# A change to a kernel

A Trainium2 kernel in raw Bass. Each change is traced through the code before it is run; then its result is given, and at the end why.

## The inputs

From the reference program:

~~~python
kernel_name = 'mk_flamingo_gated_d2_seqx_r4_8be546'
~~~

The reference program's inputs, by name, type and shape:

~~~text
x: float32 [4, 512, 256]
ctx_1024: float32 [4, 512, 256]
mask_BxS2_bf1: bool [4, 512]
g_xattn: float32 [2]
g_ffn: float32 [2]
L0_xattn_Wq: float32 [256, 256]
L0_xattn_bq: float32 [256]
L0_xattn_Wk: float32 [256, 256]
L0_xattn_bk: float32 [256]
L0_xattn_Wv: float32 [256, 256]
L0_xattn_bv: float32 [256]
L0_xattn_Wp: float32 [256, 256]
L0_xattn_bp: float32 [256]
L0_ffn_gate_w: float32 [8, 256]
L0_ffn_lb_bias: float32 [8]
L0_ffn_expert_gate_w: float32 [8, 128, 256]
L0_ffn_expert_up_w: float32 [8, 128, 256]
L0_ffn_expert_down_w: float32 [8, 256, 128]
L0_ffn_shared_gate_w: float32 [256, 256]
L0_ffn_shared_up_w: float32 [256, 256]
L0_ffn_shared_down_w: float32 [256, 256]
L1_xattn_w_sim: float32 [768]
L1_xattn_b_sim: float32 [1]
L1_xattn_W_qv: float32 [1024, 256]
L1_xattn_b_qv: float32 [256]
L1_ffn_w_gate: float32 [1024, 256]
L1_ffn_w_up: float32 [1024, 256]
L1_ffn_w_down: float32 [256, 1024]
~~~

## The kernel

This version passes the check below. Parts that the changes do not touch are left out, as marked.

~~~python
from contextlib import ExitStack
import concourse.bass as bass
from concourse import mybir
from concourse.alu_op_type import AluOpType as ALU
ACT = mybir.ActivationFunctionType
F32 = mybir.dt.float32
F32R = mybir.dt.float32r
BF16 = mybir.dt.bfloat16
F16 = mybir.dt.float16
U8 = mybir.dt.uint8
U16 = mybir.dt.uint16
AX_X = mybir.AxisListType.X
ds = bass.ds
P = 128
B = 4
S = 512
D = 256
DC = D // P
QT = S // P
T = B * QT
H = 16
HD = D // H
G = 4
NG = H // G
STEPS = B * NG
E = 8
I = 128
# ... lines 28 to 37 left out
ROWS = 4 * HD
MAX_ROW, MASK_ROW = 3 * HD, 3 * HD + 2
# ... lines 40 to 46 left out
def wait(eng, sem, value):
    if not isinstance(value, int) or value > 0:
        eng.wait_ge(sem, value)
# ... lines 50 to 73 left out
def row_statistics(nc, sb, sem, per, tag):
# ... lines 75 to 82 left out
    def vector(dve, i, tiles):
        own = slice(*tiles)
# ... lines 85 to 89 left out
        dve.tensor_tensor(tmp[:, 0, own], st[:, own, 1], st[:, own, 4], ALU.subtract)
        dve.tensor_tensor(tmp[:, 1, own], st[:, own, 1], st[:, own, 4], ALU.add)
        dve.tensor_tensor(tmp[:, 2, own], st[:, own, 2], st[:, own, 5], ALU.add).then_inc(chain, 1)
        dve.wait_ge(chain, steps + 1)
        dve.tensor_tensor(tmp[:, 3, own], tmp[:, 0, own], tmp[:, 0, own], ALU.mult)
        dve.tensor_scalar(mean[:, own], tmp[:, 1, own], 0.5, None, ALU.mult).then_inc(chain, 1)
        dve.wait_ge(chain, steps + 2)
        dve.tensor_scalar(tmp[:, 0, own], tmp[:, 3, own], 0.25, EPS, ALU.mult, ALU.add).then_inc(chain, 1)
        dve.wait_ge(chain, steps + 3)
        dve.scalar_tensor_tensor(out=tmp[:, 1, own], in0=tmp[:, 2, own], scalar=1.0 / D, in1=tmp[:, 0, own],
                                 op0=ALU.mult, op1=ALU.add).then_inc(var_ready, 1)
    def pool(pool_, i, tiles):
        own = slice(*tiles)
# ... lines 103 to 106 left out
        pool_.tensor_tensor(rstd[:, own], tmp[:, 1, own], power[:, own], ALU.pow).then_inc(rstd_ready, 1)
# ... lines 108 to 114 left out
def batch_statistics(pool, per, norm, b):
    st, tmp, steps = per["st"], norm["tmp"], norm["steps"]
    own = slice(b * QT, (b + 1) * QT)
# ... lines 118 to 122 left out
    pool.tensor_tensor(tmp[:, 0, own], st[:, own, 1], st[:, own, 4], ALU.subtract)
    pool.tensor_tensor(tmp[:, 1, own], st[:, own, 1], st[:, own, 4], ALU.add)
    pool.tensor_tensor(tmp[:, 2, own], st[:, own, 2], st[:, own, 5], ALU.add).then_inc(steps, 1)
    pool.wait_ge(steps, ready + 1)
    pool.tensor_tensor(tmp[:, 3, own], tmp[:, 0, own], tmp[:, 0, own], ALU.mult)
    pool.tensor_scalar(tmp[:, 4, own], tmp[:, 1, own], -0.5, None, ALU.mult)
    pool.tensor_scalar(tmp[:, 5, own], tmp[:, 2, own], 1.0 / D, None, ALU.mult).then_inc(steps, 1)
    pool.wait_ge(steps, ready + 2)
    pool.tensor_scalar(tmp[:, 6, own], tmp[:, 3, own], 0.25, EPS, ALU.mult, ALU.add).then_inc(steps, 1)
    pool.wait_ge(steps, ready + 3)
    pool.tensor_tensor(tmp[:, 7, own], tmp[:, 5, own], tmp[:, 6, own], ALU.add).then_inc(steps, 1)
    pool.wait_ge(steps, ready + 4)
    pool.tensor_tensor(tmp[:, 8, own], tmp[:, 7, own], norm["power"][:, 0:QT], ALU.pow).then_inc(steps, 1)
    pool.wait_ge(steps, ready + 5)
def normalise_batch(pool, per, norm, b):
# ... lines 138 to 140 left out
    for t in tiles:
        last = pool.tensor_scalar(norm["tile"](t), x_sb[:, t, :], 1.0, tmp[:, 4, t:t + 1], ALU.mult, ALU.add)
    last.then_inc(norm["centred"], 1)
    pool.wait_ge(norm["centred"], b + 1)
    for t in tiles:
        last = pool.tensor_scalar(norm["tile"](t), norm["tile"](t), tmp[:, 8, t:t + 1], 0.0, ALU.mult, ALU.add)
    last.then_inc(norm["normed"], 1)
def phase_prepare(nc, a, per, qs, ks, va):
    x_sb, c32 = per["x"], per["c32"]
    id32 = c32[:, C_ID:C_ID + P]
    cos = c32[:, C_COS:C_SIN].rearrange("p (q d) -> p q d", q=QT)
    sin = c32[:, C_SIN:C_TRI].rearrange("p (q d) -> p q d", q=QT)
    with ExitStack() as ctx:
        sb = lambda n, s, d: ctx.enter_context(nc.sbuf_tensor(n, s, d))
        ps = lambda n, s, d: ctx.enter_context(nc.psum_tensor(n, s, d))
        sem = lambda n: ctx.enter_context(nc.semaphore(n))
# ... lines 157 to 165 left out
        stack = sb("stack", [P, 2, 2, H, ROWS], F32)
# ... lines 167 to 181 left out
        va_v = va[:, :, :].rearrange("p s (k j d) -> p s k j d", k=QT, j=G)
# ... lines 183 to 204 left out
        def _(dve):
# ... lines 206 to 210 left out
            dve.tensor_scalar(mbias[:, :], per["mask"][:, :], BIG, -BIG, ALU.mult, ALU.add).then_inc(mask_done, 1)
            dve.wait_ge(mask_done, 2)
            for k in range(QT):
                m = per["mask"][:, k:T:QT].rearrange("p (b g j) -> p b g j", g=1, j=1)
                vm = va_v[:, :, k, :, HD].rearrange("p (b g) j -> p b g j", b=B)
                dve.tensor_copy(vm, m.broadcast_to([P, B, NG, G]))
# ... lines 217 to 224 left out
            def projections(n, u):
# ... lines 226 to 228 left out
                dve.tensor_tensor(qkb[:, u, H:2 * H, :], by_head(ps_kv[u][:, 0, :]), by_head(bqk[:, D:2 * D]), ALU.add)
                out = va_v[:, ds((n // QT) * NG, NG), ds(n % QT, 1), :, 0:HD].rearrange("p g k j d -> p (g k) j d")
                heads = lambda v: v.rearrange("p (g j d) -> p g j d", g=NG, j=G)
                dve.tensor_tensor(out, heads(ps_kv[u][:, 1, :]), heads(bv[:, :]), ALU.add).then_inc(kv_copied, 1)
                dve.wait_ge(proj_done, n + 1)
                dve.tensor_tensor(qkb[:, u, 0:H, :], by_head(ps_q[:, :]), by_head(bqk[:, 0:D]), ALU.add)\
                   .then_inc(q_copied, 1)
            def rotated(n, u):
                dve.wait_ge(rope_parts, n + 1)
                dve.tensor_tensor(qkr[:, u, :, :], qkr[:, u, :, :], rope2[:, :, :], ALU.add).then_inc(roped, 1)
            def low(n, u):
# ... lines 240 to 246 left out
            def step(n, u):
# ... lines 248 to 255 left out
                if live(n - 2):
                    low(n - 2, u)
# ... lines 258 to 269 left out
        def _(act):
            def high(n, u):
# ... lines 272 to 275 left out
                act.copy(slots(u, 0)[:, :, Q_HIGH, :].bitcast(F32R), of(0))
                act.copy(slots(u, 1)[:, :, K_HIGH, :].bitcast(F32R), of(H)).then_inc(high_done, 1)
            def stack_keep(n):
                for i in range(4):
                    act.wait_ge(stackT_done, 4 * n + i + 1)
                    at = (n // QT) * (H // 2) + 4 * (i % 2)
                    act.copy((ks if i // 2 else qs)[:, ds(at, 4), ds((n % QT) * P, P)], ps_st[i][:, :, :])\
                       .then_inc(stack_kept, 1)
            def step(n, u):
                if live(n - 1):
                    high(n - 1, 1 - u)
                if live(n - 3):
                    stack_keep(n - 3)
            act.dma_start(per["gates_raw"][:, :], a["gates"].to_broadcast([P, 4])).then_inc(gates, 16)
            act.dma_start(c32[:, :], a["c32"]).then_inc(consts, 16)
            act.dma_start(per["c16"][:, :].bitcast(U16), a["c16"]).then_inc(consts, 16)
            act.dma_start(per["mask_u8"][:, :], a["mask"]).then_inc(masks, 16)
            act.dma_start(bqk[:, :], a["bqk"].to_broadcast([P, 2 * D])).then_inc(weights, 16)
            act.dma_start(bv[:, :], a["bv"].to_broadcast([P, D])).then_inc(weights, 16)
            act.wait_ge(gates, 16)
            act.activation(per["gates"][:, :], per["gates_raw"][:, :], ACT.Tanh)
            schedule(act, step)
        @block.gpsimd
        def _(pool):
            pool.memset(stack[:, :, :, :, 3 * HD:ROWS], 0.0).then_inc(preset_step, 1)
            pool.wait_ge(preset_step, 1)
            pool.memset(stack[:, :, 0, :, MASK_ROW:MASK_ROW + 1], 1.0)
            pool.memset(stack[:, :, 1, :, MAX_ROW:MAX_ROW + 2], 1.0).then_inc(preset, 1)
            ln_pool(pool, 0, (0, QT))
            pool.wait_ge(consts, 16 * 2)
            def rope(n, u):
                pool.wait_ge(q_copied, n + 1)
                wait(pool, high_done, n - 1)
                wait(pool, low_done, n - 1)
                c = cos[:, ds(n % QT, 1), :].broadcast_to([P, 2 * H, HD])
                s = sin[:, ds(n % QT, 1), :]
                lo, hi = slice(0, HD // 2), slice(HD // 2, HD)
                pool.tensor_tensor(qkr[:, u, :, :], qkb[:, u, :, :], c, ALU.mult)
                wait(pool, roped, n)
                pool.tensor_tensor(rope2[:, :, lo], qkb[:, u, :, hi], s[:, :, lo].broadcast_to([P, 2 * H, HD // 2]),
                                   ALU.mult)
                pool.tensor_tensor(rope2[:, :, hi], qkb[:, u, :, lo], s[:, :, hi].broadcast_to([P, 2 * H, HD // 2]),
                                   ALU.mult).then_inc(rope_parts, 1)
            def step(n, u):
                if live(n):
                    rope(n, u)
                if isinstance(n, int) and n == 1:
                    ln_pool(pool, 1, (QT, T))
            schedule(pool, step)
        @block.tensor
        def _(pe):
            def stack_transposes(n, u):
                pe.wait_ge(low_done, n + 1)
                for i in range(4):
                    wait(pe, stack_kept, 4 * (n - 1) + i + 1)
                    for p in range(4):
                        pair = 4 * (i % 2) + p
                        last = pe.transpose(ps_st[i][:, p, :], stack[:, u, i // 2, 2 * pair:2 * pair + 2, :]
                                            .rearrange("p h r -> p (h r)"), id32)
                    last.then_inc(stackT_done, 1)
            def x_transposes(n, u):
                pe.wait_ge(xn_ready, n + 1)
                wait(pe, xT_copied, n)
                for c in range(DC):
                    last = pe.transpose(ps_T[:, c, :], xn[:, c * P:(c + 1) * P], id32)
                last.then_inc(xT_done, 1)
            def projections(n, u):
                wait(pe, kv_copied, n - 1)
                pe.wait_ge(ctx_in[u], (n // 2 + 1) * 16)
                for c in range(DC):
                    last = pe.matmul(ps_kv[u][:, :, :], ctxT[:, u, c, :], wkv[:, c, :, :], start=(c == 0),
                                     stop=(c == DC - 1))
                last.then_inc(kv_done, 1)
                pe.wait_ge(xT_copied, n + 1)
                wait(pe, q_copied, n)
                for c in range(DC):
                    last = pe.matmul(ps_q[:, :], xnT[:, u, c, :], wq[:, c, :], start=(c == 0), stop=(c == DC - 1))
                last.then_inc(proj_done, 1)
            def step(n, u):
                if live(n + 1):
                    x_transposes(n + 1, 1 - u)
                if live(n):
                    projections(n, u)
                if live(n - 3):
                    stack_transposes(n - 3, 1 - u)
            pe.wait_ge(consts, 16 * 2)
            x_transposes(0, 0)
# ... lines 363 to 372 stand in the diff
        sb = lambda n, s, d: ctx.enter_context(nc.sbuf_tensor(n, s, d))
        ps = lambda n, s, d: ctx.enter_context(nc.psum_tensor(n, s, d))
        sem = lambda n: ctx.enter_context(nc.semaphore(n))
# ... lines 376 to 383 stand in the diff
        ps_f = [ps(f"ps_f{i}", [P, 2, S], F32) for i in range(2)]
# ... lines 385 to 391 stand in the diff
        block = ctx.enter_context(nc.Block())
        rows = lambda i: slice(ROWS * i, ROWS * (i + 1))
        @block.sync
        def _(sp):
            sp.dma_start(bp[:, :], a["bp"].to_broadcast([P, D])).then_inc(bp_in, 16)
        @block.tensor
        def _(pe):
            def first_scores(n):
                wait(pe, used, n - 1)
                f, i = divmod(n, UNITS)
                qt, pair = divmod(i, 2)
                for h in range(2):
# ... lines 404 to 424 stand in the diff
                    pe.wait_ge(v_ready, s + 1)
                    wait(pe, o_copied, s)
                for j in range(G):
                    last = pe.matmul(ps_o[HPAD * j:HPAD * (j + 1), :], vst[:, s % 2, kt, HPAD * j:HPAD * (j + 1)],
                                     prob[:, kt % 2, j, :], start=(kt == 0), stop=(kt == QT - 1))
# ... lines 430 to 449 stand in the diff
                    elif s:
                        values(s - 1, QT - 1)
            values(STEPS - 1, QT - 1)
        @block.vector
        def _(dve):
            for n in range(UNITS * STEPS):
                f, i = divmod(n, UNITS)
                qt, pair = divmod(i, 2)
                if i == 0:
                    wait(dve, mt_ready, f - 1)
                dve.wait_ge(filled, n + 1)
                dve.tensor_reduce(mx[:, f % 2, qt, 2 * pair:2 * pair + 2], ps_f[n % 2][:, :, :], AX_X,
                                  ALU.max).then_inc(used, 1)
# ... lines 463 to 484 stand in the diff
                                 va[:, ds(s, 1), :].rearrange("p o (k d) -> p (o k) d", d=HD + 1)).then_inc(v_ready, 1)
            def bias(t):
                wait(pool, gated_done, 2 * t)
                pool.tensor_tensor(gated[:, :], bp[:, :], coef[:, ds(t, 1)].broadcast_to([P, D]), ALU.mult)\
                    .then_inc(gated_done, 1)
                pool.wait_ge(gated_done, 2 * t + 1)
                xs = per["x"][:, ds(t, 1), :].rearrange("p o d -> p (o d)")
                pool.tensor_tensor(xs, xs, gated[:, :], ALU.add).then_inc(gated_done, 1)
            pool.wait_ge(mt_preset, 1)
            stage_values(0, 0)
            stage_values(1, 1)
            pool.tensor_tensor(coef[:, :], per["mask"][:, :], per["gates"][:, 0:1].broadcast_to([P, T]), ALU.mult)\
                .then_inc(coef_done, 1)
# ... lines 498 to 534 stand in the diff
                    if kt == 0 and s:
                        sums_out(s - 1)
            sums_out(STEPS - 1)
def phase_project(nc, a, per, norm, qs, loads):
    x_sb, st = per["x"], per["st"]
    id32 = per["c32"][:, C_ID:C_ID + P]
    o32 = qs[:, :, :].rearrange("p h s -> p (h s)").bitcast(F32).rearrange("p (s c) -> p s c", s=STEPS)
    with ExitStack() as ctx:
        sb = lambda n, s, d: ctx.enter_context(nc.sbuf_tensor(n, s, d))
        ps = lambda n, s, d: ctx.enter_context(nc.psum_tensor(n, s, d))
        sem = lambda n: ctx.enter_context(nc.semaphore(n))
        wp = sb("wp", [P, DC, D], F32)
        stage = sb("stage", [P, 2, S], F32)
        recip = sb("recip", [P, NG, QT, G], F32)
        on = sb("on", [P, QT, D], F32)
        onT = sb("onT", [P, DC, S], F32)
        coef = per["coef"]
        ps_t = [ps(f"ps_t{i}", [P, QT, G, HPAD], F32) for i in range(2)]
        ps_o = [ps(f"ps_oT{i}", [P, DC, 2 * P], F32) for i in range(2)]
        ps_y = [ps(f"ps_y{i}", [P, 2, D], F32) for i in range(2)]
        wp_in, staged, t_done, r_done, on_done = (sem("wp_in"), sem("staged"), sem("t_done"),
                                                         sem("r_done"), sem("on_done"))
        oT_done, oT_ready, y_done, y_used = sem("oT_done"), sem("oT_ready"), sem("y_done"), sem("y_used")
        block = ctx.enter_context(nc.Block())
        @block.sync
        def _(sp):
            sp.dma_start(wp[:, :, :], a["wp"]).then_inc(wp_in, 16)
            for dst, src, arrived in loads:
                sp.dma_start(dst, src).then_inc(arrived, 16)
        @block.scalar
        def _(act):
            def stage_sums(s, u):
                wait(act, t_done, s - 1)
                act.copy(stage[:, u, :], o32[:, ds(s, 1), 0:S].rearrange("p o c -> p (o c)")).then_inc(staged, 1)
            def transposed(b):
                for i in range(2):
                    act.wait_ge(oT_done, b * 2 + i + 1)
                    last = act.copy(onT[:, :, i * 2 * P:(i + 1) * 2 * P], ps_o[i][:, :, :])
                last.then_inc(oT_ready, 1)
            for g in range(NG):
                stage_sums(g, g % 2)
            stage_sums(NG, 0)
            stage_sums(NG + 1, 1)
            transposed(0)
            with act.Fori(1, B - 1) as b:
                stage_sums(b * NG + 2, 0)
                stage_sums(b * NG + 3, 1)
                stage_sums(b * NG + 4, 0)
                stage_sums(b * NG + 5, 1)
                transposed(b)
            stage_sums(STEPS - 2, 0)
            stage_sums(STEPS - 1, 1)
            transposed(B - 1)
        @block.tensor
        def _(pe):
            def sums(b, g):
                s = b * NG + g
                pe.wait_ge(staged, s + 1)
                wait(pe, on_done, s - 1)
                for qt in range(QT):
                    last = pe.transpose(ps_t[g % 2][:, qt, :, :].rearrange("p j c -> p (j c)"),
                                        stage[:, g % 2, qt * P:(qt + 1) * P], id32)
                last.then_inc(t_done, 1)
            def transposes(b):
                pe.wait_ge(on_done, (b + 1) * NG)
                for qt in range(QT):
                    for c in range(DC):
                        last = pe.transpose(ps_o[qt // 2][:, c, (qt % 2) * P:(qt % 2 + 1) * P],
                                            on[:, qt, c * P:(c + 1) * P], id32)
                    if qt % 2:
                        last.then_inc(oT_done, 1)
            def project(b):
                pe.wait_ge(oT_ready, b + 1)
                for qt in range(QT):
                    wait(pe, y_used, b * 2 - 1 + qt // 2)
                    for c in range(DC):
                        last = pe.matmul(ps_y[qt // 2][:, qt % 2, :], onT[:, c, qt * P:(qt + 1) * P], wp[:, c, :],
                                         start=(c == 0), stop=(c == DC - 1))
                    if qt % 2:
                        last.then_inc(y_done, 1)
# ... lines 615 to 633 left out
        def _(dve):
            def normalise(b, g):
# ... lines 636 to 640 left out
                dve.tensor_tensor(on[:, :, g * G * HD:(g + 1) * G * HD].rearrange("p q (j d) -> p q j d", d=HD),
                                  ps_t[g % 2][:, :, :, 0:HD],
                                  recip[:, g, :, :].rearrange("p q (j o) -> p q j o", o=1)
                                  .broadcast_to([P, QT, G, HD]), ALU.mult).then_inc(on_done, 1)
            def residual(b):
                for h in range(2):
                    k = b * 2 + h
                    dve.wait_ge(y_done, k + 1)
                    for q in range(2):
                        xs = x_sb[:, ds(b * QT + 2 * h + q, 1), :].rearrange("p o d -> p (o d)")
                        last = dve.scalar_tensor_tensor(out=xs, in0=ps_y[h][:, q, :],
                                                        scalar=coef[:, ds(b * QT + 2 * h + q, 1)],
                                                        in1=xs, op0=ALU.mult, op1=ALU.add)
# ... lines 654 to 666 left out
def phase_experts(nc, a, per, norm, next_norm, xT_all, scratch, x_parts, w_parts, nselT, up, down, w32, wjunk,
                  wabs, up_in, w32_in):
    x_sb, c32, c16 = per["x"], per["c32"], per["c16"]
    id32 = c32[:, C_ID:C_ID + P]
    id16 = c16[:, B_ID:B_ID + P]
    order = list(range(E, NX)) + list(range(E))
    with ExitStack() as ctx:
        sb = lambda n, s, d: ctx.enter_context(nc.sbuf_tensor(n, s, d))
        ps = lambda n, s, d: ctx.enter_context(nc.psum_tensor(n, s, d))
        sem = lambda n: ctx.enter_context(nc.semaphore(n))
        sg, h = carve(scratch, [(2, S), (2, S)])
        lgT = sb("lgT", [P, S], F32)
# ... lines 679 to 694 left out
        both = sb("both", [P, 2, E, T], F32)
# ... lines 696 to 699 left out
        ps_g = [ps(f"ps_g{i}", [P, S], F32) for i in range(2)]
        ps_u = [ps(f"ps_u{i}", [P, S], F32) for i in range(2)]
        ps_y = [ps(f"ps_yE{i}", [P, 2, D], F32) for i in range(2)]
        ps_x = [ps(f"ps_xE{i}", [P, S], F32) for i in range(2)]
# ... lines 704 to 749 left out
        def _(pe):
            def transposes(b):
                for i in range(2):
                    k = 2 * b + i
                    wait(pe, kept, k - 1)
                    for q in range(2):
                        for c in range(DC):
                            last = pe.transpose(ps_T[i][:, c, q * P:(q + 1) * P],
                                                norm["tile"](b * QT + 2 * i + q)[:, c * P:(c + 1) * P], id32)
                    last.then_inc(xT_done, 1)
            def gate_up(c, k):
                e, u = order[k], k % 2
                cols = ds(c * S, S)
# ... lines 763 to 789 left out
            for c in range(DC):
                for b in range(B):
                    last = pe.matmul(ps_lgT[HPAD * b:HPAD * (b + 1), :], gw[:, c, :], xT_all[:, c, b * S:(b + 1) * S],
# ... lines 793 to 795 left out
            for q in range(QT):
                last = pe.transpose(ps_lg[:, q, :], lgT[:, q * P:(q + 1) * P], id32)
# ... lines 798 to 835 left out
        def _(act):
            def keep(k):
                act.wait_ge(xT_done, k + 1)
                act.copy(xT_all[:, :, k * 2 * P:(k + 1) * 2 * P], ps_T[k % 2]).then_inc(kept, 1)
            def high_x(c):
# ... lines 841 to 843 left out
                act.activation(xp[:, c, 0], xT_all[:, :, c * S:(c + 1) * S], ACT.Copy, scale=XS)\
# ... lines 845 to 884 left out
        def _(dve):
# ... lines 886 to 895 left out
            def weight_scales(i):
                own = lambda row: wmax[:, row, halves[i], :]
                dve.wait_ge(wmax_all, i + 1)
                dve.tensor_scalar(own(1), own(1), 1e-20, None, ALU.max).then_inc(wscale_step, 1)
                dve.wait_ge(wscale_step, 2 * i + 1)
                dve.tensor_scalar(own(3), own(1), 1.0 / (WS * XS), None, ALU.mult)
                dve.reciprocal(own(2), own(1)).then_inc(wscale_step, 1)
                dve.wait_ge(wscale_step, 2 * i + 2)
                dve.tensor_scalar(own(2), own(2), WS, None, ALU.mult).then_inc(wscale_ready, 1)
# ... lines 905 to 913 left out
            def low_x(c):
                dve.wait_ge(xhigh_done, c + 1)
                dve.scalar_tensor_tensor(out=xp[:, c, 1], in0=xT_all[:, :, c * S:(c + 1) * S], scalar=XS,
                                         in1=xp[:, c, 0], op0=ALU.mult, op1=ALU.subtract).then_inc(xsplit, 1)
            def residual(c):
                dve.wait_ge(h_used, (c + 1) * NX)
                for i in range(2):
                    xs = x_sb[:, ds(c * QT + 2 * i, 2), :]
                    dve.scalar_tensor_tensor(out=xs, in0=ps_y[i][:, :, :], scalar=per["gates"][:, 2:3], in1=xs,
                                             op0=ALU.mult, op1=ALU.add).then_inc(y_used, 1)
# ... lines 924 to 946 left out
            for b in range(B):
                last = dve.tensor_tensor(logits[:, b * QT:(b + 1) * QT, :], ps_lg[:, :, HPAD * b:HPAD * b + E],
                                         lb[:, :].rearrange("p (o e) -> p o e", o=1).broadcast_to([P, QT, E]), ALU.add)
# ... lines 950 to 952 left out
            own = score[:, :, :].rearrange("p t (e o) -> p t e o", o=1).broadcast_to([P, T, E, E])
            before = tri[:, :, :].rearrange("p (o e) f -> p o e f", o=1).broadcast_to([P, T, E, E])
            dve.tensor_tensor(beats[:, :, :, :], other, own, ALU.is_gt)
            link(dve.tensor_tensor(ties[:, :, :, :], other, own, ALU.is_equal))
            link(dve.tensor_tensor(ties[:, :, :, :], ties[:, :, :, :], before, ALU.mult))
            link(dve.tensor_tensor(beats[:, :, :, :], beats[:, :, :, :], ties[:, :, :, :], ALU.add))
            hidden(0, 0, True)
            low_w(SH)
            link(dve.tensor_reduce(rank[:, :, :], beats[:, :, :, :], AX_X, ALU.add))
# ... lines 962 to 966 left out
            link(dve.tensor_reduce(total[:, 0, :], weight, AX_X, ALU.add))
            link(dve.tensor_scalar(total[:, 1, :], total[:, 0, :], 1e-8, None, ALU.add))
# ... lines 969 to 977 left out
            dve.tensor_reduce(sums[:, :, :], both[:, :, :, :], AX_X, ALU.add).then_inc(sums_ready, 1)
# ... lines 979 to 996 left out
def phase_coattend(nc, a, per, norm, ffn, free, ctok, ctxT, wqv, w32, wabs, wq16, wstat, ctx_in):
    x_sb, c32 = per["x"], per["c32"]
    id32 = c32[:, C_ID:C_ID + P]
    with ExitStack() as ctx:
        sb = lambda n, s, d: ctx.enter_context(nc.sbuf_tensor(n, s, d))
        ps = lambda n, s, d: ctx.enter_context(nc.psum_tensor(n, s, d))
        sem = lambda n: ctx.enter_context(nc.semaphore(n))
# ... lines 1004 to 1007 left out
        e, eT, sT, junk, att, attT = carve(free, [(2, QT, D), (2, DC, S), (DC, S), (QT, D), (QT, S), (2, QT, P)])
        hqT = sb("hqT", [P, 2, DC, S], F32)
        ehT = sb("ehT", [P, 2, DC, S], F32)
# ... lines 1011 to 1016 left out
        own = sb("own", [P, QT], F32)
# ... lines 1018 to 1026 left out
        ps_S = [ps(f"ps_SC{i}", [P, S], F32) for i in range(2)]
# ... lines 1028 to 1049 left out
        def batches(eng, batch):
            batch(0, 0, False, False)
            with eng.Fori(0, (B - 2) // 2) as pair:
                for v in range(2):
                    batch(2 * pair + v + 1, (v + 1) % 2, True, False)
            batch(B - 1, (B - 1) % 2, True, True)
        @block.tensor
        def _(pe):
            def transposes(b, v):
                for i in range(2):
                    pe.wait_ge(e_ready, b * QT + 2 * i + 2)
                    for q in range(2):
                        for c in range(DC):
                            last = pe.transpose(ps_T[i][:, c, q * P:(q + 1) * P],
                                                e[:, v, 2 * i + q, c * P:(c + 1) * P], id32)
                    last.then_inc(eT_done, 1)
            def similarity(b, q):
# ... lines 1067 to 1071 left out
                for c in range(DC):
                    last = pe.matmul(ps_S[q % 2][:, :], sT[:, c, q * P:(q + 1) * P], ctxT[:, c, ds(b * S, S)],
                                     start=(c == 0), stop=(c == DC - 1))
                last.then_inc(S_done, 1)
            def attended(b, q):
# ... lines 1077 to 1080 left out
                for k in range(QT):
                    last = pe.transpose(ps_A[:, k, :], att[:, q, k * P:(k + 1) * P], id32)
# ... lines 1083 to 1091 left out
            def context_transposes(b, q):
# ... lines 1093 to 1095 left out
                for c in range(DC):
                    last = pe.transpose(ps_qT[:, c, :], hq[:, q % 2, c * P:(c + 1) * P], id32)
# ... lines 1098 to 1152 left out
        def _(dve):
            def normalise(b, v):
                for q in range(QT):
                    n = b * QT + q
                    dve.tensor_scalar(e[:, v, q, :], x_sb[:, ds(n, 1), :].rearrange("p o d -> p (o d)"),
                                      less_mean[:, ds(n, 1)], rstd[:, ds(n, 1)], ALU.add, ALU.mult)\
                       .then_inc(e_ready, 1)
            def transposed(b, v):
# ... lines 1161 to 1164 left out
                for c in range(DC):
                    last = dve.tensor_scalar(sT[:, c, :], eT[:, v, c, :], wsim[:, 1, c:c + 1],
                                             wsim[:, 0, c:c + 1], ALU.mult, ALU.add)
# ... lines 1168 to 1172 left out
            def own_part(b, v):
                for q in range(QT):
                    last = dve.tensor_tensor_reduce(out=junk[:, q, :], in0=e[:, v, q, :], in1=w1[:, :], scale=1.0,
                                                    scalar=0.0, op0=ALU.mult, op1=ALU.add,
                                                    accum_out=own[:, q:q + 1])
                last.then_inc(own_done, 1)
            def sim_maxima(b):
                dve.wait_ge(max_ready, (b + 1) * QT)
                dve.wait_ge(own_done, b + 1)
                dve.tensor_tensor(z[:, 0, :], own[:, :], nmax[:, :], ALU.subtract).then_inc(z_half, 1)
                dve.wait_ge(z_half, b + 1)
                dve.tensor_scalar(z[:, 1, :], z[:, 0, :], bsim[:, 0:1], None, ALU.add).then_inc(z_ready, 1)
# ... lines 1185 to 1197 left out
            def pooled_weights(b):
# ... lines 1199 to 1203 left out
                for c in range(DC):
                    last = dve.scalar_tensor_tensor(out=wx[:, c, :], in0=wqv[:, 3, c, :], scalar=hc[:, c:c + 1],
                                                    in1=wqv[:, 0, c, :], op0=ALU.mult, op1=ALU.add)
                last.then_inc(wx_ready, 1)
            def residual(b, q):
                n = b * QT + q
                dve.wait_ge(out_done, n + 1)
                dve.tensor_tensor(yb[:, q % 2, :], ps_T[q % 2][:, 0, :], bqv[:, :], ALU.add).then_inc(biased, 1)
                dve.wait_ge(biased, n + 1)
                xs = x_sb[:, ds(n, 1), :].rearrange("p o d -> p (o d)")
                dve.scalar_tensor_tensor(out=xs, in0=yb[:, q % 2, :], scalar=per["gates"][:, 1:2], in1=xs,
                                         op0=ALU.mult, op1=ALU.add).then_inc(out_used, 1)
# ... lines 1216 to 1257 left out
        def _(act):
            with act.Fori(0, B) as b:
# ... lines 1260 to 1264 left out
                for q in range(QT):
# ... lines 1266 to 1269 left out
                    act.copy(attT[:, q % 2, :, :], ps_A[:, :, :]).then_inc(attT_ready, 1)
# ... lines 1271 to 1274 left out
        def _(pool):
            pool.memset(ones[:, :], 1.0).then_inc(ones_ready, 1)
            batch_statistics(pool, per, norm, B - 1)
            def quantise_weights(i):
                pool.tensor_scalar(w32[:, i, :], w32[:, i, :], wstat[:, 3 + i:4 + i], MAGIC, ALU.mult, ALU.add)\
# ... lines 1280 to 1284 left out
                pool.tensor_scalar(wq16[:, i, :], w32[:, i, :], 1.0, -MAGIC, ALU.mult, ALU.add).then_inc(quant, 1)
# ... lines 1286 to 1300 left out
def phase_bitffn(nc, per, ffn, xn, free, wq16, wstat, out):
# ... lines 1302 to 1305 left out
    with ExitStack() as ctx:
        sb = lambda n, s, d: ctx.enter_context(nc.sbuf_tensor(n, s, d))
        ps = lambda n, s, d: ctx.enter_context(nc.psum_tensor(n, s, d))
        sem = lambda n: ctx.enter_context(nc.semaphore(n))
# ... lines 1310 to 1325 left out
        scale_step, scales_ready, added, ys_ready = (sem("scale_step"), sem("scales_ready"), sem("added"),
# ... lines 1327 to 1335 left out
        def _(sp):
            ov = out.rearrange("b (q p) d -> p (b q) d", p=P)
            with sp.Fori(0, T) as n:
                sp.wait_ge(added, n + 1)
# ... lines 1340 to 1342 left out
        def _(pool):
            def quantise(n, u):
                if n % QT == 0:
                    pool.wait_ge(scales_ready, n // QT + 1)
                pool.tensor_scalar(xr[:, u, :], xn[:, n, :], amax[:, SX, n:n + 1], MAGIC, ALU.mult, ALU.add)\
# ... lines 1348 to 1350 left out
                pool.tensor_scalar(xq[:, u, :], xr[:, u, :], 1.0, -MAGIC, ALU.mult, ALU.add).then_inc(xq_ready, 1)
            def rounded(n, u):
                pool.wait_ge(f_ready, n + 1)
                pool.tensor_scalar(r[:, u, :], t[:, u, :], hs[:, u, 3:4], MAGIC, ALU.mult, ALU.add).then_inc(r_ready, 1)
                pool.wait_ge(r_ready, n + 1)
                wait(pool, hT_done, n - 1)
                pool.tensor_scalar(hq[:, u, :], r[:, u, :], 1.0, -MAGIC, ALU.mult, ALU.add).then_inc(hq_ready, 1)
            def residual(n, u):
                pool.wait_ge(y_used, n + 1)
                pool.tensor_tensor(x_sb[:, n, :], x_sb[:, n, :], yg[:, u, :], ALU.add).then_inc(added, 1)
# ... lines 1361 to 1371 left out
        def _(dve):
            def scales(b):
                own = slice(b * QT, (b + 1) * QT)
                dve.wait_ge(ffn["normed"], b + 1)
                dve.tensor_reduce(amax[:, ABS, own], xn[:, own, :], AX_X, ALU.max, apply_absolute_value=True)\
                   .then_inc(scale_step, 1)
                dve.wait_ge(scale_step, 3 * b + 1)
                dve.tensor_scalar(amax[:, AMAX, own], amax[:, ABS, own], 1e-5, None, ALU.max).then_inc(scale_step, 1)
                dve.wait_ge(scale_step, 3 * b + 2)
                dve.reciprocal(amax[:, INV, own], amax[:, AMAX, own])
                dve.tensor_scalar(amax[:, AG, own], amax[:, AMAX, own], wstat[:, 0:1], 1.0 / 127.0, ALU.mult, ALU.mult)
                dve.tensor_scalar(amax[:, AU, own], amax[:, AMAX, own], wstat[:, 1:2], 1.0 / 127.0, ALU.mult, ALU.mult)\
                   .then_inc(scale_step, 1)
                dve.wait_ge(scale_step, 3 * b + 3)
                dve.tensor_scalar(amax[:, SX, own], amax[:, INV, own], 127.0, None, ALU.mult).then_inc(scales_ready, 1)
# ... lines 1387 to 1419 left out
        def _(act):
# ... lines 1421 to 1424 left out
            def transposed(n, u):
                act.wait_ge(hT_done, n + 1)
                wait(act, y_done, n - 1)
                act.copy(hqT[:, u, :, :], ps_h[:, :, :]).then_inc(hT_ready, 1)
            def scaled(n, u):
                act.wait_ge(y_done, n + 1)
                act.wait_ge(ys_ready, n + 1)
                wait(act, added, n - 1)
# ... lines 1433 to 1442 left out
        def _(pe):
# ... lines 1444 to 1449 left out
            def gate_up(n, u):
                pe.wait_ge(xT_ready, n + 1)
                for out_, w, used, done in ((ps_g, wg, silu_done, gate_done), (ps_u, wu, t_ready, up_done)):
                    wait(pe, used, n)
                    for half in range(2):
                        cols = slice(half * 512, half * 512 + 512)
# ... lines 1456 to 1482 left out
def build(nc, a, out, stop=99):
    outer = ExitStack()
    with outer:
        sb = lambda n, s, d: outer.enter_context(nc.sbuf_tensor(n, s, d))
# ... lines 1487 to 1494 left out
        sb("q_room", [P, B * H * S], BF16)
        at_k = -(-nc.sbuf_base // 32) * 32
        sb("k_room", [P, B * H * S], BF16)
        q_stacks = nc.alloc_sbuf_tensor_at("q_stacks", [P, B * H // 2, S], F32R, offset=at_q)
        k_stacks = nc.alloc_sbuf_tensor_at("k_stacks", [P, B * H // 2, S], F32R, offset=at_k)
        qs = nc.alloc_sbuf_tensor_at("qs", [P, B * H, S], BF16, offset=at_q)
        ks = nc.alloc_sbuf_tensor_at("ks", [P, B * H, S], BF16, offset=at_k)
        o32 = qs[:, :, :].rearrange("p h s -> p (h s)").bitcast(F32).rearrange("p (s c) -> p s c", s=STEPS)
        arrived = {n: outer.enter_context(nc.semaphore("arrived_" + n)) for n in ("experts", "context", "weights")}
        with ExitStack() as inner:
            va = inner.enter_context(nc.sbuf_tensor("va", [P, STEPS, QT * G * (HD + 1)], F32))
# ... lines 1506 to 1516 left out
        with ExitStack() as ctx:
# ... lines 1518 to 1526 left out
            queries = qs[:, :, :].rearrange("p h s -> p (h s)").bitcast(F32)
            halves = queries.rearrange("p (s a d) -> p s a d", s=STEPS, d=D)
            moe = batch_norm_state(nc, ctx, "_moe", lambda t: halves[:, T // 2 + t // 2, 2 + t % 2, :])
            phase_project(nc, a, per, moe, qs, loads)
            if stop > 1:
                xT_all, scratch, x_parts, w_parts = carve(queries, [(DC, T * P), (4 * S,), (DC * T * P,),
                                                                    (E * 2 * DC * P,)])
                wjunk = queries[:, B * H * S // 2 - 2 * INNER:]
# ... lines 1535 to 1538 left out
        if stop > 2:
            with ExitStack() as ctx:
# ... lines 1541 to 1543 left out
                free = qs[:, :, :].rearrange("p h s -> p (h s)").bitcast(F32)
                xn = free[:, B * H * S // 2 - T * D:].rearrange("p (t d) -> p t d", d=D)
# ... lines 1546 to 1558 left out
def constants():
# ... lines 1560 to 1563 left out
    f = np.outer(np.arange(S, dtype=np.float32), inv.astype(np.float32)).astype(np.float32)
# ... lines 1565 to 1608 left out
def kernel(**inputs):
# ... lines 1610 to 1618 left out
    out = nc.dram_tensor("out", (B, S, D), F32, kind="ExternalOutput").ap()
    build(nc, args, out)
    return run(nc, [arrays], core_ids=[0]).results[0]["out"]
~~~

## The check

Each version is built for the chip and then run in the instruction-level simulator with its race detector on. The run must end, and the outputs must be finite and agree with the reference within bounds. A version can fail by a data race, a semaphore race, a deadlock, NaN or inf, wrong values, a read of memory that it has not written, or a refusal by the build. The simulator fills memory that was never written with NaN and refuses most reads of bytes that still belong to an earlier tile. The race detector takes semaphore waits and drains, with what follows from them, as order. Queue order serves between TensorE's matmuls and transposes, except in the row-tile case below; on another engine it does not order a compute instruction's write after an earlier compute instruction's read, whatever the distance. It also counts as data races, when nothing orders them, two engines on one PSUM bank and 32-partition quadrant, reads included; two matmuls from different row tiles of one tiling mode into one bank and quadrant; and two Pool instructions in which different Q7 cores both read or both write the same 16 partitions, the cores being counted from each operand's start partition. A wait on an engine's compute instruction covers its earlier compute instructions. Most reads of SBUF or PSUM bytes last written under another tensor's name are refused, padding included.

## Change 1, to the kernel above

~~~diff
--- before.py
+++ after.py
@@ -363,10 +363,10 @@
             pe.wait_ge(weights, 16 * 5)
             schedule(pe, step)
 def score_slot(s, kt, j):
-    added = (0, 0, 1 + j // 2, 2)[kt] if s + 1 < STEPS else 0
-    return 2 + (QT * G + 2) * s + G * kt + j + added
-def max_slot(f, pair):
-    return score_slot(f - 1, 2, 2 * pair) - 1 if f else pair
+    added = kt // 2 if s + 1 < STEPS else 0
+    return 1 + (QT * G + 1) * s + G * kt + j + added
+def max_slot(f):
+    return score_slot(f - 1, 2, 0) - 1 if f else 0
 def phase_attend(nc, a, per, qs, ks, va, o32):
     id32 = per["c32"][:, C_ID:C_ID + P]
     with ExitStack() as ctx:
@@ -376,8 +376,9 @@
         prob = sb("prob", [P, 2, G, S], F32)
         vst = sb("vst", [P, 2, QT, G * HPAD], F32)
         mx = sb("mx", [P, 2, QT, G], F32)
-        mt = sb("mt", [P, 2, QT, G, ROWS], F32)
-        minus = sb("minus", [P, 2, S], F32)
+        mt = sb("mt", [P, 2, QT, 2, ROWS], F32)
+        minus = sb("minus", [P, 2, S], F32R)
+        pick = sb("pick", [P, 2, P], F32R)
         bp = sb("bp", [P, D], F32)
         gated = sb("gated", [P, D], F32)
         coef = per["coef"]
@@ -385,7 +386,7 @@
         ps_s = [ps(f"ps_s{i}", [P, S], F32) for i in range(3)]
         ps_o = ps("ps_o", [P, S], F32)
         filled, used = sem("filled"), sem("used")
-        mt_preset, mt_half, mt_ready, lowered = sem("mt_preset"), sem("mt_half"), sem("mt_ready"), sem("lowered")
+        mt_preset, mt_half, mt_ready, pick_preset = sem("mt_preset"), sem("mt_half"), sem("mt_ready"), sem("pick_preset")
         slot_done, slot_read, pv_done, o_copied = sem("slot_done"), sem("slot_read"), sem("pv_done"), sem("o_copied")
         v_preset, v_ready = sem("v_preset"), sem("v_ready")
         bp_in, coef_done, gated_done = sem("bp_in"), sem("coef_done"), sem("gated_done")
@@ -404,21 +405,26 @@
                     last = pe.matmul(ps_f[n % 2][:, h, :], qs[rows(h), 2 * f + pair, qt * P:(qt + 1) * P],
                                      ks[rows(h), 2 * f + pair, :], start=True, stop=True)
                 last.then_inc(filled, 1)
-            def maxima(f, pair):
-                n = max_slot(f, pair)
+            def maxima(f):
+                n = max_slot(f)
                 pe.wait_ge(mt_ready, f + 1)
                 wait(pe, slot_read, n - 2)
                 for qt in range(QT):
                     last = pe.transpose(ps_s[n % 3][:, qt * P:(qt + 1) * P],
-                                        mt[:, f % 2, qt, 2 * pair:2 * pair + 2, :]
-                                        .rearrange("p h r -> p (h r)"), id32)
+                                        mt[:, f % 2, qt, :, :].rearrange("p h r -> p (h r)"), id32)
                 last.then_inc(slot_done, 1)
+            def lowered(s, kt, j):
+                n = score_slot(s, kt, j)
+                pair, h = divmod(j, 2)
+                if kt == 0 and j == 0:
+                    pe.wait_ge(slot_read, max_slot(s) + 1)
+                wait(pe, slot_read, n - 2)
+                pe.matmul(ps_s[n % 3][:, :], pick[rows(h), pair, :], minus[rows(h), s % 2, :], start=True, stop=False)
             def scores(s, kt, j):
                 n = score_slot(s, kt, j)
-                wait(pe, slot_read, n - 2)
                 pair, h = divmod(j, 2)
                 pe.matmul(ps_s[n % 3][:, :], ks[rows(h), 2 * s + pair, kt * P:(kt + 1) * P],
-                          qs[rows(h), 2 * s + pair, :], start=True, stop=True).then_inc(slot_done, 1)
+                          qs[rows(h), 2 * s + pair, :], start=False, stop=True).then_inc(slot_done, 1)
             def values(s, kt):
                 pe.wait_ge(slot_read, score_slot(s, kt, G - 1) + 1)
                 if kt == 0:
@@ -430,20 +436,23 @@
                 last.then_inc(pv_done, 1)
             for n in range(UNITS + 2):
                 first_scores(n)
-            for pair in range(2):
-                maxima(0, pair)
+            maxima(0)
             for n in range(UNITS + 2, LEAD):
                 first_scores(n)
+            pe.wait_ge(pick_preset, 5)
+            lowered(0, 0, 0)
             for s in range(STEPS):
-                pe.wait_ge(lowered, 2 * (s + 1))
                 for kt in range(QT):
                     for half in range(2):
                         ahead = UNITS * s + LEAD + 2 * kt + half
                         if ahead < UNITS * STEPS:
                             first_scores(ahead)
-                        if kt == 2 and s + 1 < STEPS:
-                            maxima(s + 1, half)
+                        if kt == 2 and half == 0 and s + 1 < STEPS:
+                            maxima(s + 1)
                         for j in (2 * half, 2 * half + 1):
+                            then = (s * QT + kt) * G + j + 1
+                            if then < STEPS * QT * G:
+                                lowered(then // (QT * G), then // G % QT, then % G)
                             scores(s, kt, j)
                     if kt:
                         values(s, kt - 1)
@@ -463,22 +472,26 @@
         @block.gpsimd
         def _(pool):
             pool.memset(mt[:, :, :, :, :], 0.0).then_inc(mt_preset, 1)
+            pool.memset(pick[:, :, :].bitcast(F32), 0.0).then_inc(pick_preset, 1)
+            pool.wait_ge(pick_preset, 1)
+            for h in range(2):
+                for pair in range(2):
+                    at = ROWS * h + ROWS // 2 * pair
+                    pool.memset(pick[at:at + 2, pair, :].bitcast(F32), 1.0).then_inc(pick_preset, 1)
             pool.memset(vst[:, :, :, :], 0.0).then_inc(v_preset, 1)
             pool.wait_ge(v_preset, 1)
             def split(f):
                 pool.wait_ge(used, UNITS * (f + 1))
                 if f > 1:
-                    pool.wait_ge(slot_done, max_slot(f - 2, 1) + 1)
-                high, low = mt[:, f % 2, :, :, MAX_ROW], mt[:, f % 2, :, :, MAX_ROW + 1]
-                pool.tensor_scalar(high.bitcast(F32R), mx[:, f % 2, :, :], -1.0, None, ALU.mult).then_inc(mt_half, 1)
+                    pool.wait_ge(slot_done, max_slot(f - 2) + 1)
+                own = mt[:, f % 2, :, :, :].rearrange("p q h (a c) -> p q a h c", a=2)
+                high, low = own[:, :, :, :, 0], own[:, :, :, :, 1]
+                m = mx[:, f % 2, :, :].rearrange("p q (a h) -> p q a h", h=2)
+                pool.tensor_scalar(high.bitcast(F32R), m, -1.0, None, ALU.mult).then_inc(mt_half, 1)
                 pool.wait_ge(mt_half, 2 * f + 1)
-                pool.tensor_tensor(low, mx[:, f % 2, :, :], high, ALU.add).then_inc(mt_half, 1)
+                pool.tensor_tensor(low, m, high, ALU.add).then_inc(mt_half, 1)
                 pool.wait_ge(mt_half, 2 * f + 2)
                 pool.tensor_scalar(low, low, -1.0, None, ALU.mult).then_inc(mt_ready, 1)
-            def lower(f, pair):
-                pool.wait_ge(slot_read, max_slot(f, pair) + 1)
-                own = qs[:, 2 * f + pair, :]
-                pool.tensor_tensor(own, minus[:, pair, :], own.bitcast(F32), ALU.add).then_inc(lowered, 1)
             def stage_values(s, u):
                 wait(pool, pv_done, QT * (s - 1))
                 pool.tensor_copy(vst[:, u, :, :].rearrange("p k (j c) -> p (k j) c", c=HPAD)[:, :, 0:HD + 1],
@@ -498,37 +511,33 @@
             pool.wait_ge(coef_done, 1)
             pool.wait_ge(bp_in, 16)
             split(0)
-            for pair in range(2):
-                lower(0, pair)
             for s in range(STEPS):
                 if s > 1:
                     stage_values(s, s % 2)
                 if s + 1 < STEPS:
                     split(s + 1)
-                    for pair in range(2):
-                        lower(s + 1, pair)
                 bias(s)
         @block.scalar
         def _(act):
-            def copy_maxima(f, pair):
-                n = max_slot(f, pair)
+            def copy_maxima(f):
+                n = max_slot(f)
                 act.wait_ge(slot_done, n + 1)
-                wait(act, lowered, 2 * (f - 1) + pair + 1)
-                act.copy(minus[:, pair, :], ps_s[n % 3][:, :]).then_inc(slot_read, 1)
+                if f > 1:
+                    act.wait_ge(slot_done, score_slot(f - 2, QT - 1, G - 1) + 1)
+                act.copy(minus[:, f % 2, :], ps_s[n % 3][:, :]).then_inc(slot_read, 1)
             def exps(s, kt):
                 wait(act, pv_done, s * QT + kt - 1)
                 for j in range(G):
                     n = score_slot(s, kt, j)
-                    if kt == 2 and j % 2 == 0 and s + 1 < STEPS:
-                        copy_maxima(s + 1, j // 2)
+                    if kt == 2 and j == 0 and s + 1 < STEPS:
+                        copy_maxima(s + 1)
                     act.wait_ge(slot_done, n + 1)
                     act.activation(prob[:, kt % 2, j, :], ps_s[n % 3][:, :], ACT.Exp, scale=SCALE)\
                        .then_inc(slot_read, 1)
             def sums_out(s):
                 act.wait_ge(pv_done, QT * (s + 1))
                 act.copy(o32[:, s, 0:S], ps_o[:, :]).then_inc(o_copied, 1)
-            for pair in range(2):
-                copy_maxima(0, pair)
+            copy_maxima(0)
             for s in range(STEPS):
                 for kt in range(QT):
                     exps(s, kt)
~~~

### Trace

1. Hunks in order.
- `score_slot`/`max_slot`: one maxima slot per step, 17 slots a step.
- Allocations: `mt` shrinks to [P,2,QT,2,ROWS]; `minus` becomes F32R, indexed by step parity; new `pick` [P,2,P] F32R.
- Semaphore `lowered` is replaced by `pick_preset`.
- PE: `maxima(f)` does four transposes; new `lowered` matmul (`start=True`) opens each `ps_s` slot; `scores` becomes `start=False`.
- PE loop: waits `pick_preset` 5, issues `lowered` one slot ahead of `scores`.
- Pool: memsets of `pick`; `split` writes columns 0, 1, 32, 33 of each 64-block; `lower` removed.
- ACT: `copy_maxima(f)` once per step, with a new `slot_done` wait.

2. Slot numbers. ROWS = 64. `score_slot(0,kt,j)`: kt 0 gives 1..4, kt 1 gives 5..8, kt 2 gives 10..13, kt 3 gives 14..17. `max_slot(1)` = 10 - 1 = 9, `max_slot(0)` = 0. Step 1 starts at 18, `max_slot(2)` = 26. Last step s = 15: 256..271, no gap. PE increments `slot_done` in slot order (maxima 9 comes before `scores(0,2,0)` = 10), and ACT increments `slot_read` in the same order, `copy_maxima(s + 1)` before exp 10. The counts match.

3. Does the early `lowered` deadlock? `lowered` for slot n waits `slot_read >= n - 2`, meaning exp n-3 has finished. It is issued just before `scores` n-1, so slots up to n-2 are issued. At the gap: `lowered(0,2,0)`, n = 10, is issued before `scores` 8 and waits `slot_read >= 8`, exp of slot 7, whose `scores` is already issued. That exp needs `pv_done >= s*QT + kt - 1` = 0 for kt 1; satisfied. For s = 1, kt 1, `pv_done >= 4` comes from `values(0, 3)`, issued after kt 0 of step 1. Bank 10 % 3 = 1 is slot 7's bank, and the wait frees it. `maxima(1)` waits `slot_read >= 7` for bank 0, slot 6's bank. `lowered(s,0,0)` waits `slot_read >= max_slot(s) + 1`, the copy made in the middle of step s-1. At s = 0 that is `slot_read >= 1`, from `copy_maxima(0)`, which needs only `maxima(0)`. No cycle appears.

4. Do the accumulation bits survive? The Trainium skill, PSUM — Partial Sum Buffer, states that a first matmul clears the bits only in its own bank. Each `ps_s[i]` is [P, 512] F32, a full 2 KiB bank. Between `lowered` n and `scores` n the PE writes `ps_s` banks (n-1)%3 and (n+1)%3, plus `ps_f` and `ps_o`. At the gap the writes are slot 8 (bank 2), maxima 9 (bank 0) and `lowered` 11 (bank 2, after `slot_read >= 9`, exp 8). Bank 1 of slot 10 is untouched, so `scores` adds onto the bias.

5. Row tiles within one slot. `lowered` and `scores` for the same (s,kt,j) both use `rows(h)` with h = j % 2, the same 64-row tile, so queue order serves. Reuse of the bank from slot n-3, often the other row tile, passes through `slot_done`, the exp and `slot_read`. Neighbours from opposite row tiles go to different banks.

6. Values. `own[p,q,a,h,c]` is column 64h + 32a + c of the block for qt. After the transpose, `minus` row 64h + 32·pair holds −max high and the next row holds the low part, for head 2·pair + h. `m` is indexed `(a h)`, which matches `mx[..., 2*pair + h]`. `pick` has ones on partitions `at`, `at+1` with at = 0, 32 (h = 0) and 64, 96 (h = 1), in plane `pair`. `pick[rows(h), pair, :]` therefore selects exactly those two rows and sums them into all 128 key partitions. The other `mt` columns are zero from the `mt` memset, which `pool.wait_ge(mt_preset, 1)` orders. With `lower` gone the MAX rows of `qs` keep the 0.0 of the `stack` memset, so the old path contributes nothing. The arithmetic matches the old scheme.

7. `minus` and `mt` reuse. `copy_maxima(f)` overwrites parity f%2, last read by `lowered(f-2, ...)`. It waits on `scores(f-2,3,3)`, a later PE instruction, which covers the earlier ones. The read of `minus` in step s is ordered by the wait at kt 0, j 0, and later PE instructions follow it. `split(f)` waits `slot_done >= max_slot(f-2) + 1` before rewriting `mt`. The removed `lowered` semaphore guarded only `qs` writes and `minus`; the first are gone and the second has its own wait.

8. Legality and space. The memset starts 0, 32, 64, 96 are quadrant starts. Both `lowered` operands are F32R and start at the same partition, like the `qs`/`ks` matmuls beside them. ACT writes `minus` as F32R directly. `pick` is written through `.bitcast(F32)` under its own name, whole, before `pe.wait_ge(pick_preset, 5)`; whether the builder objects to an F32 writer of an F32R operand the Trainium skill does not say. `mt` loses 4 KiB and `pick` adds 1 KiB, so space falls.

9. The new Pool memsets against their neighbours. The Trainium skill, GPSIMD Engine Reference, warns that consecutive Pool instructions are no barrier between Q7 cores. The check counts cores from each operand's start partition. After `pool.wait_ge(pick_preset, 1)` the queue holds, with no wait among them:
- `pick[0:2]`: core 0 writes group 0..15.
- `pick[32:34]`: start 32, core 0 writes group 32..47.
- `pick[64:66]`: core 0 writes group 64..79.
- `pick[96:98]`: core 0 writes group 96..111.
- `pool.memset(vst[:, :, :, :], 0.0)`: start 0, so core 2 writes 32..47, core 4 writes 64..79, core 6 writes 96..111.

10. Is anything ordering these? The zero memset of `pick` and the `mt` memset are closed by the wait on `pick_preset` 1. The four ones-memsets touch different groups, so they do not conflict among themselves. The `vst` memset follows the fourth at once. The next line, `pool.wait_ge(v_preset, 1)`, comes after the `vst` memset, and Pool never waits on `pick_preset` 2..5 before it. So core 0 of `pick[32:34]` and core 2 of the `vst` memset both write partitions 32..47 with no semaphore or drain between them. The check's rule speaks of the same 16 partitions, not the same bytes, so different tensors do not exempt the pair. The same holds for 64 and 96. These lines run once at the start of the phase, on every schedule.

11. Semaphores. `pick_preset` reaches 1 only from the zero memset, since the other four are issued after the wait; 5 needs all five. `slot_done` and `slot_read` each keep a single in-order producer.

12. Weighing. Slot arithmetic, bank reuse, accumulation and values close in steps 2 to 7. The one fault the printed lines show is the unordered pair of step 10, certain on every schedule and met at the head of `phase_attend`, ahead of any use of the new matmuls. A builder objection to the F32 memset of `pick` would come earlier, but no printed line supports it. The forecast is a data race between the offset `pick` memsets and the `vst` memset on Pool.

Verdict before the run: it fails with a data race (chance of passing: 17 in 100).

### Result

The version failed with a data race.

~~~text
RaceCondition: Serialization hazard (Pool instruction with Q7 core 0 writing SBUF partitions 32-47 then Pool instruction with Q7 core 2 writing SBUF partitions 32-47): the earlier instruction is Pool instruction #63 and engine Pool is only synchronized with Pool instructions through #61 when the current instruction issues; two Q7 cores both reading, or both writing, the same 16 SBUF partitions at the same time can corrupt data and hang the Pool engine (seen on trn2 hardware). Make the Pool engine wait for the earlier instruction's completion before it issues the current one.
Earlier instruction:
I-2911 :  PL Memset out=[dt.float32@pick_set+8320:[[256, 2], [1, 128]]] mode=Const constant=1065353216  update:S[pick_preset]++1
Current instruction:
I-2914 :  PL Memset out=[dt.float32@vst_set:[[1024, 128], [1, 1024]]] mode=Const constant=0  update:S[v_preset]++1
~~~

## Trying a fix

Step 10 found it. I-2911 is its pick[32:34] memset, Pool #63, where core 0 writes partitions 32-47; I-2914 is the vst memset, where core 2 does. Pool is synchronized only through #61. A completion wait for all ones-memsets is needed before vst.

~~~diff
--- before.py
+++ after.py
@@ -479,4 +479,5 @@
                     at = ROWS * h + ROWS // 2 * pair
                     pool.memset(pick[at:at + 2, pair, :].bitcast(F32), 1.0).then_inc(pick_preset, 1)
+            pool.wait_ge(pick_preset, 5)
             pool.memset(vst[:, :, :, :], 0.0).then_inc(v_preset, 1)
             pool.wait_ge(v_preset, 1)
~~~

The zero memset and the four ones-memsets each add 1, so 5 means all have finished before vst is written. The three offset starts, 32, 64 and 96, are covered together. All five increments stand before the wait, so it cannot deadlock, and space is unchanged. The remaining risk is a fault in the new matmuls or maxima layout that the early stop hid; slots, accumulation and values close when recounted. Chance of passing: 87 in 100.

The patched version passed the check.

The pass confirms that waiting for all five increments of `pick_preset` before the `vst` memset closes the reported pair and that no further fault stood behind it in the simulator; the patched version was not run on a chip. The patch cures the fault. It gives up only the overlap of the ones-memsets with the `vst` memset, and keeps the whole change. Of the four ones-memsets only those at 32, 64 and 96 need the wait: at partition 0 core 0 does the writing in both memsets.

## Why change 1 failed

The deciding rule comes from the check and the message: cores are counted from an operand's start partition, and two cores may not write the same 16 partitions unordered, whatever the tensor. In the kernel before change 1 the `vst` memset followed only the `mt` memset in this block, both starting at partition 0, so the cores coincided.

The message reports that such a pair can corrupt data and hang the Pool engine, as seen on trn2 hardware.

The trace in hindsight. Steps 9 and 10 decided it and hold; the pairs at 64 and 96 are not reported, likely because the run stopped first.

Step 8's doubt about the F32 memset of `pick` is settled: the build accepted it, and the patched version keeps it. That pass also bears out the conclusions of steps 2 to 7, in the simulator only. Step 8's "like the `qs`/`ks` matmuls" rested on the left-out call that passes those tensors. Step 3 left `first_scores` and the `mt_ready` wait untraced, which depend on the unprinted `UNITS` and `LEAD`.

To carry over. When a change adds a Pool instruction whose operand starts at a partition other than its neighbours' start, count the Q7 cores from each start partition. Where different cores both read or both write the same 16 partitions, check that a semaphore wait or a drain orders the two instructions, even when they touch different tensors.
